# A change to a kernel

A Trainium2 kernel in Tile. Each change is traced through the code before it is run; then its result is given, and at the end why.

## The inputs

From the reference program:

~~~python
kernel_name = 'mk_macaron_d1_jaxref_r4_a535d3'
~~~

The reference program's inputs, by name, type and shape:

~~~text
L0_attn_x: float32 [1, 4096, 256]
L0_attn_WQ: float32 [16, 16, 256]
L0_attn_WK: float32 [16, 16, 256]
L0_attn_WV: float32 [16, 16, 256]
L0_attn_WO: float32 [16, 256, 16]
L0_ffn_W_exp: float32 [256, 1024]
L0_ffn_b_exp: float32 [1024]
L0_ffn_up_weights: float32 [10, 512, 2, 2]
L0_ffn_up_bias: float32 [1024]
L0_ffn_down_weights: float32 [10, 512, 2, 2]
L0_ffn_W_con: float32 [1024, 256]
L0_ffn_b_con: float32 [256]
L0_ffn_down_bias: float32 [256]
~~~

## The kernel

This version passes the check below.

~~~python
from contextlib import ExitStack
import numpy as np
import concourse.bass as bass
import concourse.tile as tile
from concourse import mybir
from concourse._compat import with_exitstack
F32 = mybir.dt.float32
F32R = mybir.dt.float32r
BF16 = mybir.dt.bfloat16
AF = mybir.ActivationFunctionType
ALU = mybir.AluOpType
AX = mybir.AxisListType
P = 128
D = 256
HID = 1024
NH = 16
CH = 512
NST = 10
NEG = -1.0e30
LEAD = 24
PMD = 2.0
PND = 2.5
LFRAC = 0.6
NK = 6
NXT = 5
LASTF = 0.0
AVH = 3
NS = 3
@with_exitstack
def kernel_body(
    ctx: ExitStack,
    tc: tile.TileContext,
    x: bass.AP,
    wexp: bass.AP,
    wcon: bass.AP,
    bfly: bass.AP,
    upb: bass.AP,
    brow: bass.AP,
    wproj: bass.AP,
    cmat: bass.AP,
    cmask: bass.AP,
    out: bass.AP,
):
    nc = tc.nc
    NCH = x.shape[0] // CH
    cpool = ctx.enter_context(tc.tile_pool(name="cpool", bufs=1))
    dpool = ctx.enter_context(tc.tile_pool(name="dpool", bufs=1, space=bass.MemoryType.DRAM))
    ps = ctx.enter_context(tc.tile_pool(name="ps", bufs=1, space=bass.MemoryType.PSUM))
    psav = ctx.enter_context(tc.tile_pool(name="psav", bufs=1, space=bass.MemoryType.PSUM))
    def bank(name, tag="x", dt=F32):
        return ps.tile([P, CH], dt, tag=tag, name=name, bufs={"x": 7 - NS, "s": NS}[tag])
    tables = {"cur": None, "last": {}, "n": 0}
    def after(ins, others, reason):
        for o in others:
            tc.add_manual_dep(
                ins.ins, o.ins.name, mybir.DependencyInfo(mybir.DependencyClass.NoSync, mybir.DependencyReason.DATA), reason=reason
            )
    def act(ins, table=None):
        if table is None:
            return ins
        if tables["cur"] != table:
            tables["prev"] = tables["last"].get(tables["cur"], [])[-24:]
            tables["last"][table] = []
            tables["cur"] = table
        after(ins, tables["prev"], "table")
        tables["last"][table].append(ins)
        return ins
    ident = cpool.tile([P, P], F32, tag="ident", name="ident")
    identb = cpool.tile([P, P], BF16, tag="identb", name="identb")
    mask = cpool.tile([P, CH], F32, tag="mask", name="mask")
    hb = cpool.tile([P, D], F32, tag="hb", name="hb")
    mhalf = cpool.tile([P, 4], F32, tag="mhalf", name="mhalf")
    ones = cpool.tile([3, 4, CH], BF16, tag="ones", name="ones")
    beff = cpool.tile([P, 8], F32, tag="beff", name="beff")
    wup_h = cpool.tile([P, 2, HID], F32R, tag="wup_h", name="wup_h")
    wup_l = cpool.tile([P, 2, HID], F32R, tag="wup_l", name="wup_l")
    wdn_h = cpool.tile([P, 8, D], F32R, tag="wdn_h", name="wdn_h")
    wdn_l = cpool.tile([P, 8, D], F32R, tag="wdn_l", name="wdn_l")
    wp_h = cpool.tile([P, 4, 2, D], F32R, tag="wp_h", name="wp_h")
    wp_l = cpool.tile([P, 4, 2, D], F32R, tag="wp_l", name="wp_l")
    avb = [psav.tile([P, CH], F32, tag=f"av{i}", name=f"av{i}") for i in range(1)]
    kd = [[dpool.tile([96, 8, CH], BF16, tag=f"kd{c}_{h}", name=f"kd{c}_{h}") for h in range(2)] for c in range(NCH)]
    qd = [[dpool.tile([96, 8, CH], BF16, tag=f"qd{c}_{h}", name=f"qd{c}_{h}") for h in range(2)] for c in range(NCH)]
    vd = [dpool.tile([P, 4, 4, 4, 17], F32, tag=f"vd{c}", name=f"vd{c}") for c in range(NCH)]
    w0 = ctx.enter_context(tc.tile_pool(name="w0", bufs=1))
    def xhatT(src, name):
        st = w0.tile([P, 4, 6], F32, tag="st", name=f"st{name}", bufs=2)
        mv = w0.tile([P, 4, 2], F32, tag="mv", name=f"mv{name}", bufs=2)
        ve = w0.tile([P, 4], F32, tag="ve", name=f"ve{name}", bufs=2)
        rs = w0.tile([P, 4], F32, tag="rs", name=f"rs{name}", bufs=2)
        xh = w0.tile([P, 4, D], F32, tag="xh", name=f"xh{name}", bufs=1)
        for t in range(4):
            nc.vector.bn_stats(st[:, t, :], src[:, t, :])
            nc.vector.bn_aggr(mv[:, t, :], st[:, t, :])
        nc.gpsimd.tensor_scalar(ve, mv[:, :, 1], 1e-5, None, op0=ALU.add)
        nc.gpsimd.tensor_tensor(rs, ve, mhalf, ALU.pow)
        yield 0.0, 3.4
        for t in range(4):
            nc.vector.tensor_scalar(
                xh[:, t, :], src[:, t, :], mv[:, t, 0:1], rs[:, t : t + 1], op0=ALU.subtract, op1=ALU.mult
            )
        yield 0.0, 1.6
        return (yield from transpose_split(xh, name))
    def transpose_split(src, name):
        th = w0.tile([P, 2, CH], F32R, tag="th", name=f"th{name}", bufs=2)
        tl = w0.tile([P, 2, CH], F32R, tag="tl", name=f"tl{name}", bufs=2)
        for kc in range(2):
            pp = bank(f"ptr{name}{kc}")
            for t in range(4):
                nc.tensor.transpose(pp[:, t * P : (t + 1) * P], src[:, t, kc * P : (kc + 1) * P], ident)
            act(nc.scalar.activation(th[:, kc, :], pp, AF.Identity))
            nc.vector.tensor_tensor(tl[:, kc, :], pp, th[:, kc, :].bitcast(F32), ALU.subtract)
            yield 0.45, 0.0
        yield 0.0, 1.5
        return th, tl
    def prod3(dst, lhs, rhs):
        n = 0
        for kc in range(2):
            for a, b in ((0, 0), (0, 1), (1, 0)):
                nc.tensor.matmul(dst, lhs[a](kc), rhs[b](kc), start=(n == 0), stop=(n == 5))
                n += 1
    def ffn(th, tl, dst, name):
        yb = [bank(f"yb{name}{i}") for i in range(2)]
        def down(m, gh, gl):
            for t in range(4):
                o = yb[t // 2][:, (t % 2) * D : (t % 2 + 1) * D]
                tk = slice(t * P, (t + 1) * P)
                for i, (g, w) in enumerate(((gh, wdn_h), (gh, wdn_l), (gl, wdn_h))):
                    nc.tensor.matmul(
                        o,
                        g[:, tk],
                        w[:, m, :],
                        start=(m == 0 and t % 2 == 0 and i == 0),
                        stop=(m == 7 and t % 2 == 1 and i == 2),
                        skip_group_check=True,
                    )
        pend = []
        for m in range(8):
            pu = bank(f"pu{name}{m}", "x")
            ms = slice(m * P, (m + 1) * P)
            prod3(
                pu,
                [lambda k: wup_h[:, k, ms], lambda k: wup_l[:, k, ms]],
                [lambda k: th[:, k, :], lambda k: tl[:, k, :]],
            )
            g32 = w0.tile([P, CH], F32, tag="g32", name=f"g32{name}{m}", bufs=2)
            gh = w0.tile([P, CH], F32R, tag="gh", name=f"gh{name}{m}", bufs=3)
            gl = w0.tile([P, CH], F32R, tag="gl", name=f"gl{name}{m}", bufs=3)
            act(nc.scalar.activation(gh, pu, AF.Gelu, bias=beff[:, m : m + 1]), "gelu")
            act(nc.scalar.activation(g32, pu, AF.Gelu, bias=beff[:, m : m + 1]), "gelu")
            nc.gpsimd.tensor_tensor(gl, g32, gh.bitcast(F32), ALU.subtract)
            pend.append((m, gh, gl))
            if m == 4:
                nc.gpsimd.tensor_tensor(dst, dst, hb.unsqueeze(1).broadcast_to([P, 4, D]), ALU.add)
            yield 1.3, 0.0
            if len(pend) == 3:
                down(*pend.pop(0))
                yield 1.3, 0.0
        for p in pend:
            down(*p)
            yield 1.3, 0.0
        for i in range(2):
            dv = dst[:, 2 * i : 2 * i + 2, :]
            nc.vector.tensor_tensor(dv, yb[i].rearrange("p (t d) -> p t d", t=2), dv, ALU.add)
        yield "done"
        yield 0.0, 1.0
    x1s = {}
    def part_a(c):
        n = f"a{c}"
        xt = w0.tile([P, 4, D], F32, tag="x", name=f"x{n}", bufs=NXT)
        nc.sync.dma_start(xt, x[c * CH : (c + 1) * CH, :].rearrange("(t p) d -> p t d", p=P))
        yield 0.0, 0.0
        th, tl = yield from xhatT(xt, n)
        yield "head"
        x1 = x1s[c] = xt
        yield from ffn(th, tl, x1, n)
        th, tl = yield from xhatT(x1, n + "b")
        xs = [lambda k: th[:, k, :], lambda k: tl[:, k, :]]
        for j in range(2):
            for half in range(2):
                pq = bank(f"pq{n}{j}{half}")
                hs = slice(half * P, (half + 1) * P)
                prod3(pq, [lambda k: wp_h[:, j, k, hs], lambda k: wp_l[:, j, k, hs]], xs)
                pt = w1.tile([P, 3, CH], BF16, tag="pt", name=f"pt{n}{j}{half}", bufs=2)
                r1 = w1.tile([P, CH], F32, tag="r1", name=f"r1{n}{j}{half}", bufs=2)
                act(nc.scalar.activation(pt[:, 0, :], pq, AF.Identity))
                nc.vector.tensor_tensor(r1, pq, pt[:, 0, :], ALU.subtract)
                act(nc.scalar.activation(pt[:, 1, :], r1, AF.Identity))
                nc.gpsimd.tensor_tensor(pt[:, 2, :], r1, pt[:, 1, :], ALU.subtract)
                d = (qd, kd)[j][c][half]
                dv = d[0:96].rearrange("(r k) h q -> (k h) r q", k=16)
                if j == 1:
                    nc.sync.dma_start(dv[:, 0:3, :], pt)
                    nc.sync.dma_start(dv[:, 3:5, :], pt[:, 0:2, :])
                    nc.sync.dma_start(dv[:, 5, :], pt[:, 0, :])
                else:
                    nc.sync.dma_start(dv[:, 0:3, :], pt[:, 0:1, :].broadcast_to([P, 3, CH]))
                    nc.sync.dma_start(dv[:, 3:5, :], pt[:, 1:2, :].broadcast_to([P, 2, CH]))
                    nc.sync.dma_start(dv[:, 5, :], pt[:, 2, :])
                yield 1.3, 0.3
        vs = w1.tile([P, 4, 4, 4, 17], F32, tag="vs", name=f"vs{n}", bufs=1)
        nc.gpsimd.memset(vs[:, :, :, :, 16], 1.0)
        for i in range(2):
            pv = bank(f"pv{n}{i}")
            for tt in range(2):
                t = 2 * i + tt
                tk = slice(t * P, (t + 1) * P)
                o = pv[:, tt * D : (tt + 1) * D]
                k = 0
                for kc in range(2):
                    for a, b in ((th, wp_h), (th, wp_l), (tl, wp_h)):
                        nc.tensor.matmul(
                            o, a[:, kc, tk], b[:, 2, kc, :], start=(tt == 0 and k == 0), stop=(tt == 1 and k == 5), skip_group_check=True
                        )
                        k += 1
                act(
                    nc.scalar.activation(
                        vs[:, :, t, :, 0:16], o.rearrange("p (g h v) -> p g h v", g=4, h=4), AF.Identity
                    )
                )
            yield 1.4, 0.3
        nc.sync.dma_start(vd[c], vs)
        yield 0.0, 0.0
    attns = {}
    def part_c(c):
        n = f"c{c}"
        th, tl = yield from transpose_split(attns.pop(c), n)
        x1 = x1s.pop(c)
        x2 = x1
        for i in range(2):
            po = bank(f"po{n}{i}")
            for tt in range(2):
                t = 2 * i + tt
                tk = slice(t * P, (t + 1) * P)
                o = po[:, tt * D : (tt + 1) * D]
                k = 0
                for kc in range(2):
                    for a, b in ((th, wp_h), (th, wp_l), (tl, wp_h)):
                        nc.tensor.matmul(
                            o, a[:, kc, tk], b[:, 3, kc, :], start=(tt == 0 and k == 0), stop=(tt == 1 and k == 5), skip_group_check=True
                        )
                        k += 1
            nc.vector.tensor_tensor(
                x2[:, 2 * i : 2 * i + 2, :], po.rearrange("p (t d) -> p t d", t=2), x1[:, 2 * i : 2 * i + 2, :], ALU.add
            )
            yield 1.4, 0.3
        th, tl = yield from xhatT(x2, n + "b")
        yield "head"
        yield from ffn(th, tl, x2, n)
        nc.sync.dma_start(out[c * CH : (c + 1) * CH, :].rearrange("(t p) d -> p t d", p=P), x2)
        yield 0.0, 0.0
    kring = []
    kpos = [0]
    qtiles = {}
    def load_k(c, g, kc, which):
        kt = kring[kpos[0] % NK]
        kpos[0] += 1
        h0 = (g % 2) * 4
        nc.sync.dma_start(kt[0:96], kd[kc][g // 2][:, h0 : h0 + 4, :])
        return kt
    def s_stream(c, g):
        qt = w1.tile([99, 4, CH], BF16, tag="qt", name=f"qt{c}_{g}", bufs=3)
        h0 = (g % 2) * 4
        nc.sync.dma_start(qt[0:96], qd[c][g // 2][:, h0 : h0 + 4, :])
        qtiles[c, g] = qt
        mx = w1.tile([P, 4, 4, NCH], F32, tag="mx", name=f"mx{c}_{g}", bufs=2)
        for kc in range(c + 1):
            kt = load_k(c, g, kc, "s")
            for t in range(4):
                for h in range(4):
                    sp = bank(f"s{c}_{g}_{kc}_{t}_{h}", "s")
                    w = CH if kc < c else (t + 1) * P
                    nc.tensor.matmul(sp[:, :w], qt[0:96, h, t * P : (t + 1) * P], kt[0:96, h, :w], start=True, stop=True)
                    if kc < c:
                        nc.vector.tensor_reduce(out=mx[:, t, h, kc : kc + 1], in_=sp, axis=AX.X, op=ALU.max)
                    else:
                        jk = w1.tile([P, CH], BF16, tag="jk", name="jk", bufs=3)
                        nc.vector.tensor_tensor_reduce(
                            out=jk[:, :w],
                            in0=sp[:, :w],
                            in1=mask[:, CH - w : CH],
                            scale=1.0,
                            scalar=NEG,
                            op0=ALU.add,
                            op1=ALU.max,
                            accum_out=mx[:, t, h, kc : kc + 1],
                        )
                    yield
        nm = w1.tile([P, 4, 4], F32, tag="nm", name=f"nm{c}_{g}", bufs=2)
        r1 = w1.tile([P, 4, 4], F32, tag="nr1", name=f"nr1{c}_{g}", bufs=2)
        mp = w1.tile([P, 4, 3, 4], BF16, tag="mp", name=f"mp{c}_{g}", bufs=2)
        if c == 0:
            nc.gpsimd.tensor_scalar(nm, mx[:, :, :, 0], -1.0, None, op0=ALU.mult)
        else:
            nc.vector.tensor_reduce(out=nm, in_=mx[:, :, :, : c + 1], axis=AX.X, op=ALU.max, negate=True)
        nc.gpsimd.tensor_copy(mp[:, :, 0, :], nm)
        nc.gpsimd.tensor_tensor(r1, nm, mp[:, :, 0, :], ALU.subtract)
        nc.gpsimd.tensor_copy(mp[:, :, 1, :], r1)
        nc.gpsimd.tensor_tensor(mp[:, :, 2, :], r1, mp[:, :, 1, :], ALU.subtract)
        def rows():
            pm = bank(f"pm{c}_{g}", "x", BF16)
            for t in range(4):
                nc.tensor.transpose(pm[:12, t * P : (t + 1) * P], mp[:, t].rearrange("p r h -> p (r h)"), identb)
            mt = w1.tile([12, CH], BF16, tag="mt", name=f"mt{c}_{g}", bufs=2)
            act(nc.scalar.activation(mt, pm[:12, :], AF.Identity))
            for r in range(3):
                nc.sync.dma_start(qt[96 + r : 97 + r, :, :], mt[4 * r : 4 * r + 4, :])
        defer(PMD, ("pm", c, g), rows)
        yield
    def st_stream(c, g):
        qt = qtiles.pop((c, g))
        av = avb[(4 * c + g) % len(avb)]
        nkb = 4 * (c + 1)
        kt = vt = None
        def avmm(kb, ptiles, vt):
            off = max(0, kb - 4 * c) * P
            for h in range(4):
                nc.tensor.matmul(
                    av[32 * h : 32 * h + 17, off:],
                    vt[:, kb % 4, h, :],
                    ptiles[h][:, : CH - off],
                    start=(kb == 0),
                    stop=(kb == nkb - 1),
                    tile_position=(0, 32 * h),
                    skip_group_check=True,
                )
        pend = None
        for kb in range(nkb):
            kc = kb // 4
            if kb % 4 == 0:
                kt = load_k(c, g, kc, "t")
                vt = w1.tile([P, 4, 4, 17], F32, tag="vt", name=f"vt{c}_{g}_{kc}", bufs=3)
                nc.sync.dma_start(vt, vd[kc][:, g])
            off = max(0, kb - 4 * c) * P
            w = CH - off
            pts = []
            for h in range(4):
                sp = bank(f"st{c}_{g}_{kb}_{h}", "x")
                nc.tensor.matmul(
                    sp[:, :w], kt[:, h, (kb % 4) * P : (kb % 4 + 1) * P], qt[:, h, off:], start=True, stop=True
                )
                pt = w1.tile([P, CH], F32, tag="p", name=f"p{c}_{g}_{kb}_{h}", bufs=8)
                act(nc.scalar.activation(pt[:, :w], sp[:, :w], AF.Exp, scale=0.25), "exp")
                if kb >= 4 * c:
                    nc.gpsimd.affine_select(pt[:, :P], pt[:, :P], [[1, P]], ALU.is_ge, 0.0, base=0, channel_multiplier=-1)
                pts.append(pt)
                if h == AVH and pend is not None:
                    yield 0.43
                    avmm(*pend)
                    yield 0.91
                elif h != 0 and h != 2:
                    yield 0.43
            pend = (kb, pts, vt)
        avmm(*pend)
        yield 0.91
        ev = w1.tile([P, CH], F32, tag="ev", name=f"ev{c}_{g}", bufs=2)
        act(nc.scalar.activation(ev, av, AF.Identity))
        def normalize():
            if g == 0:
                attns[c] = w1.tile([P, 4, D], F32, tag="attn", name=f"attn{c}", bufs=2)
            pn = bank(f"pn{c}_{g}")
            for t in range(4):
                nc.tensor.transpose(pn[:, t * P : (t + 1) * P], ev[:, t * P : (t + 1) * P], ident)
            pv = pn.rearrange("p (t h v) -> p t h v", t=4, h=4)
            rc = w1.tile([P, 4, 4], F32, tag="rc", name=f"rc{c}_{g}", bufs=2)
            nc.vector.reciprocal(rc, pv[:, :, :, 16])
            nc.vector.tensor_tensor(
                attns[c][:, :, g * 64 : (g + 1) * 64].rearrange("p t (h v) -> p t h v", h=4),
                pv[:, :, :, 0:16],
                rc.unsqueeze(3).broadcast_to([P, 4, 4, 16]),
                ALU.mult,
            )
        defer(PND, ("pn", c, g), normalize)
        yield 0.0
    now = [0.0]
    deferred = []
    def defer(delay, key, fn):
        deferred.append((now[0] + delay, key, fn))
    def flush(match=None):
        for d in list(deferred):
            if d[0] <= now[0] or (match is not None and match(d[1])):
                deferred.remove(d)
                d[2]()
    groups = [(c, g) for c in range(NCH) for g in range(4)]
    s_units = [16 * (c + 1) + 1 for c, _ in groups]
    def s_all():
        for c, g in groups:
            yield from s_stream(c, g)
    s_iter = s_all()
    s_done = 0
    def s_to(pos):
        nonlocal s_done
        while s_done < pos:
            if next(s_iter, "end") == "end":
                s_done = 1 << 30
            else:
                s_done += 1
    class Lane:
        def __init__(self, gen, start=None):
            self.gen, self.start = gen, start
            self.ready, self.state = 0.0, "new"
        def step(self):
            if self.state == "new":
                self.state = "head"
                if self.start:
                    self.start()
            elif self.state == "at_ffn":
                self.state = "ffn"
            try:
                k = next(self.gen)
            except StopIteration:
                self.state = "end"
                return
            if k == "head":
                self.state = "at_ffn"
            elif k == "done":
                self.state = "tail"
            else:
                now[0] += k[0]
                self.ready = now[0] + k[1]
    def drive(lanes, goal, tick=lambda: None):
        while not goal():
            busy = any(f.state == "ffn" for f in lanes)
            free = [f for f in lanes if f.state != "end" and not (f.state == "at_ffn" and busy)]
            ready = [f for f in free if f.ready <= now[0]]
            if not ready:
                now[0] = min(f.ready for f in free)
                continue
            heads = [f for f in ready if f.state in ("new", "head")]
            (heads or ready)[0].step()
            flush()
            tick()
    fa = [Lane(part_a(c)) for c in range(NCH)]
    fc = [
        Lane(part_c(c), lambda c=c: flush(lambda k: k[0] == "pn" and k[1] == c))
        for c in range(NCH)
    ]
    with tc.tile_pool(name="prep", bufs=1) as prep, tc.tile_pool(name="prep2", bufs=2) as prep2:
        sel = prep.tile([P, 7, 2, P], F32, tag="sel", name="sel")
        bf = prep.tile([P, 2, NST, 8, 2], F32, tag="bf", name="bf")
        we = prep.tile([P, 8, D + 1], F32, tag="we", name="we")
        wc = prep.tile([P, 8, D], F32, tag="wc", name="wc")
        ub = prep.tile([P, 8], F32, tag="ub", name="ub")
        wp = prep.tile([P, 4, 2, D], F32, tag="wp", name="wp")
        br = prep.tile([P, 2, D], F32, tag="br", name="br")
        nc.sync.dma_start(bf, bfly)
        nc.sync.dma_start(sel, cmat[:, P:].rearrange("p (t b q) -> p t b q", t=7, b=2))
        nc.sync.dma_start(wc, wcon)
        nc.sync.dma_start(we, wexp)
        nc.sync.dma_start(ident, cmat[:, :P])
        fa[0].step()
        nc.sync.dma_start(ub, upb)
        nc.sync.dma_start(br[:, 0, :], brow[0:1, :].broadcast_to([P, D]))
        nc.sync.dma_start(br[:, 1, :], brow[1:2, :].broadcast_to([P, D]))
        nc.sync.dma_start(wp, wproj)
        nc.sync.dma_start(mask, cmask)
        nc.gpsimd.memset(mhalf, -0.5)
        nc.gpsimd.memset(ones, 1.0)
        for a in avb:
            nc.vector.memset(a, 0.0)
        def chain(w, order):
            up = order[0] == 0
            cur = prep2.tile([P, 8, P], F32, tag=f"t{w}", name=f"t{w}_0")
            nc.vector.tensor_copy(cur[:, :, 0:2], bf[:, w, order[0], :, :])
            n = 2
            for t in order[1:]:
                new = prep2.tile([P, 8, P], F32, tag=f"t{w}", name=f"t{w}_{t}")
                for b in range(2):
                    pp = bank("pp", "sx"[w])
                    pv = pp[:, : 8 * n].rearrange("p (c j) -> p c j", c=8)
                    nc.tensor.matmul(pv, sel[:, t, b, :], cur[:, :, :n], start=True, stop=True)
                    o = new[:, :, b * n : (b + 1) * n] if up else new[:, :, b : b + 2 * n - 1 : 2]
                    nc.vector.tensor_tensor(o, pv, bf[:, w, t, :, b : b + 1].broadcast_to([P, 8, n]), ALU.mult)
                cur = new
                n *= 2
            return cur
        def cross(src, dst, n, w, t):
            s = 1 << (t - 7)
            for c in range(8):
                b = (c >> (t - 7)) & 1
                tmp = prep2.tile([P, D + 1], F32, tag=f"tb{w}", name="tb", bufs=4)
                nc.scalar.activation(tmp[:, :n], src[:, c, :n], AF.Copy, scale=bf[:, w, t, c, b : b + 1])
                nc.vector.scalar_tensor_tensor(
                    dst[:, c, :n], src[:, c ^ s, :n], bf[:, w, t, c, 1 - b : 2 - b], tmp[:, :n], op0=ALU.mult, op1=ALU.add
                )
        tup = chain(0, [6, 5, 4, 3, 2, 1, 0])
        tdn = chain(1, [0, 1, 2, 3, 4, 5, 6])
        u = prep.tile([P, 8, D + 1], F32, tag="u", name="u")
        for c in range(8):
            pp = bank("pu", "s")
            nc.tensor.matmul(pp[:, : D + 1], tup[:, c, :], we[:, c, :], start=True, stop=True)
            nc.scalar.activation(u[:, c, :], pp[:, : D + 1], AF.Identity)
        cross(u, we, D + 1, 0, 7)
        cross(we, u, D + 1, 0, 8)
        cross(u, we, D + 1, 0, 9)
        u = we
        nc.vector.tensor_tensor(beff, u[:, :, D], ub, ALU.add)
        for m4 in range(2):
            for kc in range(2):
                pp = bank("pt", "s")
                for j in range(4):
                    nc.tensor.transpose(pp[:, j * P : (j + 1) * P], u[:, 4 * m4 + j, kc * P : (kc + 1) * P], ident)
                sl = slice(m4 * CH, (m4 + 1) * CH)
                nc.scalar.activation(wup_h[:, kc, sl], pp, AF.Identity)
                nc.vector.tensor_tensor(wup_l[:, kc, sl], pp, wup_h[:, kc, sl].bitcast(F32), ALU.subtract)
        drive(fa[:1], lambda: fa[0].state == "at_ffn")
        v = prep.tile([P, 8, D], F32, tag="v", name="v")
        cross(wc, v, D, 1, 9)
        cross(v, wc, D, 1, 8)
        cross(wc, v, D, 1, 7)
        for c in range(8):
            pp = bank("pd", "s")
            nc.tensor.matmul(pp[:, :D], tdn[:, c, :], v[:, c, :D], start=True, stop=True)
            wt = prep2.tile([P, D], F32, tag="wt", name="wt")
            nc.scalar.activation(wt, pp[:, :D], AF.Copy, scale=0.5)
            nc.scalar.activation(wdn_h[:, c, :], pp[:, :D], AF.Copy, scale=0.5)
            nc.gpsimd.tensor_tensor(wdn_l[:, c, :], wt, wdn_h[:, c, :].bitcast(F32), ALU.subtract)
        hb2 = prep.tile([P, D], F32, tag="hb2", name="hb2")
        nc.vector.tensor_tensor(hb2, br[:, 0, :], br[:, 1, :], ALU.add)
        nc.vector.tensor_scalar_mul(hb, hb2, 0.5)
        nc.vector.tensor_copy(identb, ident)
        drive(fa[:2], lambda: fa[0].state in ("tail", "end"))
        for j in range(4):
            nc.scalar.activation(wp_h[:, j], wp[:, j], AF.Identity)
            nc.gpsimd.tensor_tensor(wp_l[:, j], wp[:, j], wp_h[:, j].bitcast(F32), ALU.subtract)
    w1 = ctx.enter_context(tc.tile_pool(name="w1", bufs=1))
    for i in range(NK):
        kt = w1.tile([99, 4, CH], BF16, tag=f"kt{i}", name=f"kt{i}")
        nc.sync.dma_start(kt[96:99], ones)
        kring.append(kt)
    if NCH > 1:
        drive(fa[:2], lambda: fa[0].state == "end" and fa[1].state in ("tail", "end"))
    else:
        drive(fa[:1], lambda: fa[0].state == "end")
    s_to(s_units[0])
    queue = []
    for c in range(NCH):
        queue.append([fa[1], fa[2]] if c == 0 and NCH > 2 else [fa[1]] if c == 0 and NCH > 1 else [])
        if c >= 1:
            queue[c].append(fc[c - 1])
            if c + 2 < NCH:
                queue[c].append(fa[c + 2])
    A_COST, C_COST = 36.0, 27.0
    s_start = 0
    pend = []
    for i, (c, g) in enumerate(groups):
        if g == 0:
            pend += queue[c]
            t_fill = sum(C_COST if f in fc else A_COST for f in pend) - (27.0 if c == 0 else 0.0)
            done = 0.0
            total = 4 * (4 * (c + 1) * 1.78)
            el = 0.0 if c + 1 < NCH else -total * LASTF
        if g == 2 and c + 1 < NCH:
            drive(pend, lambda: fa[c + 1].state == "end")
        s_start += s_units[i]
        nxt = s_units[i + 1] if i + 1 < len(groups) else 0
        s_to(s_start)
        flush(lambda k: k == ("pm", c, g))
        lead = min(LEAD, LFRAC * nxt)
        span = total / 4 + t_fill / 4
        eg = 0.0
        t0 = now[0]
        def s_adv():
            f = min(1.0, max((now[0] - t0) / span, eg / (total / 4)))
            s_to(s_start + nxt * f + lead)
        for cost in st_stream(c, g):
            now[0] += cost
            el += cost
            eg += cost
            flush()
            s_adv()
            while pend and done < t_fill * el / (total if el <= total else el):
                free = [f for f in pend if f.ready <= now[0] and f.state != "end"]
                if free and free[0] is not pend[0]:
                    free = [f for f in free if f.state in ("new", "head")]
                if not free:
                    break
                f = free[0]
                if f.state == "at_ffn" and len(pend) > 1 and pend[1].state in ("new", "head"):
                    if pend[1].ready <= now[0]:
                        f = pend[1]
                    else:
                        break
                t1 = now[0]
                f.step()
                done += now[0] - t1
                flush()
                s_adv()
                while f.state == "ffn":
                    t1 = now[0]
                    f.step()
                    done += now[0] - t1
                    flush()
                    s_adv()
                pend = [f for f in pend if f.state != "end"]
    flush(lambda k: True)
    drive(pend + [fc[NCH - 1]], lambda: fc[NCH - 1].state == "end")
def _layout(i):
    f = np.float32
    g = lambda n: np.asarray(i[n])
    x = g("L0_attn_x")[0]
    we = np.concatenate([g("L0_ffn_W_exp").T, g("L0_ffn_b_exp")[:, None]], 1).reshape(8, P, D + 1).transpose(1, 0, 2)
    wc = g("L0_ffn_W_con").reshape(8, P, D).transpose(1, 0, 2)
    def scal(w, transposed):
        i = np.arange(HID)
        o = np.empty((NST, HID, 2), w.dtype)
        for t in range(NST):
            s = 1 << t
            k = (i // (2 * s)) * s + i % s
            r = (i >> t) & 1
            for b in range(2):
                o[t, :, b] = w[t, k, b, r] if transposed(t) else w[t, k, r, b]
        return o.reshape(NST, 8, P, 2).transpose(2, 0, 1, 3)
    bfly = np.stack(
        [scal(g("L0_ffn_up_weights"), lambda t: t < 7), scal(g("L0_ffn_down_weights"), lambda t: t >= 7)], 1
    )
    upb = g("L0_ffn_up_bias").reshape(8, P).T
    brow = np.stack([g("L0_ffn_b_con"), g("L0_ffn_down_bias")])
    qk = lambda w: w.reshape(2, 8, 16, D).transpose(3, 0, 2, 1).reshape(D, D)
    wv = g("L0_attn_WV").reshape(D, D).T
    wo = g("L0_attn_WO").transpose(0, 2, 1).reshape(D, D)
    wproj = np.stack([qk(g("L0_attn_WQ")), qk(g("L0_attn_WK")), wv, wo]).reshape(4, 2, P, D).transpose(2, 0, 1, 3)
    eye = np.eye(P, dtype=f)
    i = np.arange(P)
    sel = [eye[:, (i & ~(1 << t)) | (b << t)] for t in range(7) for b in range(2)]
    cmat = np.concatenate([eye] + sel, 1)
    cmask = np.zeros((P, CH), f)
    cmask[:, CH - P :] = np.where(np.arange(P)[None, :] <= np.arange(P)[:, None], 0.0, NEG)
    r = dict(x=x, wexp=we, wcon=wc, bfly=bfly, upb=upb, brow=brow, wproj=wproj, cmat=cmat, cmask=cmask)
    return {k: np.ascontiguousarray(v) for k, v in r.items()}
def kernel(**inputs):
    import concourse.bacc as _bacc
    from concourse.bass_utils import run_bass_kernel_spmd as _run
    nc = _bacc.Bacc("TRN2", target_bir_lowering=False, num_devices=1)
    arrays, args = {}, []
    for name, a in _layout(inputs).items():
        arrays[f"in_{name}"] = a
        args.append(nc.dram_tensor(f"in_{name}", a.shape, mybir.dt.from_np(a.dtype), kind="ExternalInput").ap())
    shape = arrays["in_x"].shape
    args.append(nc.dram_tensor("out", shape, F32, kind="ExternalOutput").ap())
    with tile.TileContext(nc) as tc:
        kernel_body(tc, *args)
    r = _run(nc, [arrays], core_ids=[0])
    return r.results[0]["out"].reshape(1, *shape)
~~~

## The check

Each version is built for the chip and then run in the instruction-level simulator with its race detector on. The run must end, and the outputs must be finite and agree with the reference within bounds. A version can fail by a data race, a semaphore race, a deadlock, NaN or inf, wrong values, a read of memory that it has not written, or a refusal by the build. The simulator fills memory that was never written with NaN and refuses most reads of bytes that still belong to an earlier tile. Tile gives a tile its slot at its first write; tiles of one tag take their slots in the order in which the code first writes them, while other ready work may be reordered; a deadlock over slots is found when the kernel is built.

## Change 1, to the kernel above

~~~diff
--- before.py
+++ after.py
@@ -19,6 +19,8 @@
 NEG = -1.0e30
 LEAD = 24
 PMD = 2.0
+SRATE = 0.6
+NPRE = 3
 PND = 2.5
 LFRAC = 0.6
 NK = 6
@@ -102,6 +104,7 @@
         yield 0.0, 1.6
         return (yield from transpose_split(xh, name))
     def transpose_split(src, name):
+        yield "want"
         th = w0.tile([P, 2, CH], F32R, tag="th", name=f"th{name}", bufs=2)
         tl = w0.tile([P, 2, CH], F32R, tag="tl", name=f"tl{name}", bufs=2)
         for kc in range(2):
@@ -150,6 +153,8 @@
             act(nc.scalar.activation(g32, pu, AF.Gelu, bias=beff[:, m : m + 1]), "gelu")
             nc.gpsimd.tensor_tensor(gl, g32, gh.bitcast(F32), ALU.subtract)
             pend.append((m, gh, gl))
+            if m == 7:
+                slots[0] -= 1
             if m == 4:
                 nc.gpsimd.tensor_tensor(dst, dst, hb.unsqueeze(1).broadcast_to([P, 4, D]), ALU.add)
             yield 1.3, 0.0
@@ -165,6 +170,7 @@
         yield "done"
         yield 0.0, 1.0
     x1s = {}
+    slots = [0]
     def part_a(c):
         n = f"a{c}"
         xt = w0.tile([P, 4, D], F32, tag="x", name=f"x{n}", bufs=NXT)
@@ -220,6 +226,7 @@
                 )
             yield 1.4, 0.3
         nc.sync.dma_start(vd[c], vs)
+        slots[0] -= 1
         yield 0.0, 0.0
     attns = {}
     def part_c(c):
@@ -244,6 +251,7 @@
                 x2[:, 2 * i : 2 * i + 2, :], po.rearrange("p (t d) -> p t d", t=2), x1[:, 2 * i : 2 * i + 2, :], ALU.add
             )
             yield 1.4, 0.3
+        slots[0] -= 1
         th, tl = yield from xhatT(x2, n + "b")
         yield "head"
         yield from ffn(th, tl, x2, n)
@@ -381,10 +389,14 @@
             if d[0] <= now[0] or (match is not None and match(d[1])):
                 deferred.remove(d)
                 d[2]()
-    groups = [(c, g) for c in range(NCH) for g in range(4)]
+    phases = [[(c, g) for g in range(4) for c in range(min(2, NCH))]]
+    phases += [[(c, g) for g in range(4)] for c in range(2, NCH)]
+    groups = [x for p in phases for x in p]
     s_units = [16 * (c + 1) + 1 for c, _ in groups]
+    pend = []
     def s_all():
         for c, g in groups:
+            drive(pend, lambda: fa[c].state == "end")
             yield from s_stream(c, g)
     s_iter = s_all()
     s_done = 0
@@ -396,9 +408,11 @@
             else:
                 s_done += 1
     class Lane:
-        def __init__(self, gen, start=None):
+        def __init__(self, gen, left, start=None):
             self.gen, self.start = gen, start
+            self.left = left
             self.ready, self.state = 0.0, "new"
+            self.want, self.wanted = False, 0
         def step(self):
             if self.state == "new":
                 self.state = "head"
@@ -406,33 +420,49 @@
                     self.start()
             elif self.state == "at_ffn":
                 self.state = "ffn"
+            if self.want:
+                self.want = False
+                self.wanted += 1
+                slots[0] += 1
             try:
                 k = next(self.gen)
             except StopIteration:
                 self.state = "end"
                 return
-            if k == "head":
+            if k == "want":
+                self.want = True
+            elif k == "head":
                 self.state = "at_ffn"
             elif k == "done":
                 self.state = "tail"
             else:
                 now[0] += k[0]
+                self.left -= k[0]
                 self.ready = now[0] + k[1]
+    def may(f, lanes):
+        if f.state == "end" or f.ready > now[0]:
+            return False
+        if f.state == "at_ffn" and any(o.state == "ffn" for o in lanes):
+            return False
+        if not f.want:
+            return True
+        if slots[0] >= 2:
+            return False
+        before = lanes[: lanes.index(f)]
+        return slots[0] == 0 or not any(o.state == "tail" and o.wanted < 2 for o in before)
     def drive(lanes, goal, tick=lambda: None):
         while not goal():
-            busy = any(f.state == "ffn" for f in lanes)
-            free = [f for f in lanes if f.state != "end" and not (f.state == "at_ffn" and busy)]
-            ready = [f for f in free if f.ready <= now[0]]
+            ready = [f for f in lanes if may(f, lanes)]
             if not ready:
-                now[0] = min(f.ready for f in free)
+                now[0] = min(f.ready for f in lanes if f.state != "end" and f.ready > now[0])
                 continue
             heads = [f for f in ready if f.state in ("new", "head")]
             (heads or ready)[0].step()
             flush()
             tick()
-    fa = [Lane(part_a(c)) for c in range(NCH)]
+    fa = [Lane(part_a(c), 31.0) for c in range(NCH)]
     fc = [
-        Lane(part_c(c), lambda c=c: flush(lambda k: k[0] == "pn" and k[1] == c))
+        Lane(part_c(c), 26.0, lambda c=c: flush(lambda k: k[0] == "pn" and k[1] == c))
         for c in range(NCH)
     ]
     with tc.tile_pool(name="prep", bufs=1) as prep, tc.tile_pool(name="prep2", bufs=2) as prep2:
@@ -528,73 +558,79 @@
         kt = w1.tile([99, 4, CH], BF16, tag=f"kt{i}", name=f"kt{i}")
         nc.sync.dma_start(kt[96:99], ones)
         kring.append(kt)
-    if NCH > 1:
-        drive(fa[:2], lambda: fa[0].state == "end" and fa[1].state in ("tail", "end"))
-    else:
-        drive(fa[:1], lambda: fa[0].state == "end")
+    since = [None]
+    def early():
+        if fa[0].state != "end":
+            return
+        if since[0] is None:
+            since[0] = now[0]
+        n = s_units[0] if fa[min(1, NCH - 1)].state != "end" else sum(s_units[:2])
+        s_to(min(n, int((now[0] - since[0]) / SRATE)))
+    n = min(NPRE, NCH)
+    drive(fa[:n], lambda: fa[0].state == "end" and fa[n - 1].state in ("tail", "end"), early)
+    pend += [f for f in fa[:n] if f.state != "end"]
     s_to(s_units[0])
-    queue = []
-    for c in range(NCH):
-        queue.append([fa[1], fa[2]] if c == 0 and NCH > 2 else [fa[1]] if c == 0 and NCH > 1 else [])
-        if c >= 1:
-            queue[c].append(fc[c - 1])
-            if c + 2 < NCH:
-                queue[c].append(fa[c + 2])
-    A_COST, C_COST = 36.0, 27.0
+    i = 0
     s_start = 0
-    pend = []
-    for i, (c, g) in enumerate(groups):
-        if g == 0:
-            pend += queue[c]
-            t_fill = sum(C_COST if f in fc else A_COST for f in pend) - (27.0 if c == 0 else 0.0)
-            done = 0.0
-            total = 4 * (4 * (c + 1) * 1.78)
-            el = 0.0 if c + 1 < NCH else -total * LASTF
-        if g == 2 and c + 1 < NCH:
-            drive(pend, lambda: fa[c + 1].state == "end")
-        s_start += s_units[i]
-        nxt = s_units[i + 1] if i + 1 < len(groups) else 0
-        s_to(s_start)
-        flush(lambda k: k == ("pm", c, g))
-        lead = min(LEAD, LFRAC * nxt)
-        span = total / 4 + t_fill / 4
-        eg = 0.0
-        t0 = now[0]
-        def s_adv():
-            f = min(1.0, max((now[0] - t0) / span, eg / (total / 4)))
-            s_to(s_start + nxt * f + lead)
-        for cost in st_stream(c, g):
-            now[0] += cost
-            el += cost
-            eg += cost
-            flush()
-            s_adv()
-            while pend and done < t_fill * el / (total if el <= total else el):
-                free = [f for f in pend if f.ready <= now[0] and f.state != "end"]
-                if free and free[0] is not pend[0]:
-                    free = [f for f in free if f.state in ("new", "head")]
-                if not free:
-                    break
-                f = free[0]
-                if f.state == "at_ffn" and len(pend) > 1 and pend[1].state in ("new", "head"):
-                    if pend[1].ready <= now[0]:
-                        f = pend[1]
-                    else:
-                        break
+    for p, members in enumerate(phases):
+        last = p + 1 == len(phases)
+        if p == 0:
+            pend += fa[n:4]
+        else:
+            pend += [fc[p]] if p > 1 else fc[:2]
+            pend += fa[p + 3 : p + 4]
+        t_fill = sum(f.left for f in pend)
+        done = 0.0
+        total = sum(4 * (c + 1) * 1.78 for c, _ in members)
+        el = -total * LASTF if last else 0.0
+        for c, g in members:
+            s_start += s_units[i]
+            i += 1
+            nxt = s_units[i] if i < len(groups) else 0
+            s_to(s_start)
+            flush(lambda k: k == ("pm", c, g))
+            lead = min(LEAD, LFRAC * nxt)
+            share = 4 * (c + 1) * 1.78
+            span = share * (1 + t_fill / total)
+            eg = 0.0
+            t0 = now[0]
+            def s_adv():
+                f = min(1.0, max((now[0] - t0) / span, eg / share))
+                s_to(s_start + nxt * f + lead)
+            def put(f):
+                nonlocal done
                 t1 = now[0]
                 f.step()
                 done += now[0] - t1
                 flush()
                 s_adv()
-                while f.state == "ffn":
-                    t1 = now[0]
-                    f.step()
-                    done += now[0] - t1
-                    flush()
-                    s_adv()
-                pend = [f for f in pend if f.state != "end"]
+            for cost in st_stream(c, g):
+                now[0] += cost
+                el += cost
+                eg += cost
+                flush()
+                s_adv()
+                while pend and done < t_fill * el / max(total, el):
+                    free = [f for f in pend if may(f, pend)]
+                    if free and free[0] is not pend[0]:
+                        free = [f for f in free if f.state in ("new", "head")]
+                    if not free:
+                        break
+                    f = free[0]
+                    if f.state == "at_ffn" and len(pend) > 1 and pend[1].state in ("new", "head"):
+                        if may(pend[1], pend):
+                            f = pend[1]
+                        elif pend[1].ready > now[0]:
+                            break
+                    put(f)
+                    while f.state == "ffn":
+                        put(f)
+                    pend[:] = [f for f in pend if f.state != "end"]
     flush(lambda k: True)
-    drive(pend + [fc[NCH - 1]], lambda: fc[NCH - 1].state == "end")
+    pend.append(fc[NCH - 1])
+    if NCH == 2:
+        pend.insert(0, fc[0])
+    drive(pend, lambda: all(f.state == "end" for f in pend))
 def _layout(i):
     f = np.float32
     g = lambda n: np.asarray(i[n])
~~~

### Trace

1. The diff, hunk by hunk.
- Constants `SRATE`, `NPRE` are added.
- `transpose_split` gains `yield "want"` before tags `th`, `tl` (bufs=2) and before its `ptr` banks (tag `x`, 7-3=4 slots).
- `ffn` at `m == 7`, the end of `part_a` and the middle of `part_c` do `slots[0] -= 1`; `slots = [0]` is new.
- `groups` is reordered by `phases`: chunks 0 and 1 interleave by g. `pend` moves up; `s_all` calls `drive(pend, ...)`.
- `Lane` gains `left`, `want`, `wanted`; `may` is new; `drive` uses it. The lane lists get costs.
- The start-up drive becomes `fa[:n]` with n = min(3, NCH) and the tick `early`.
- The main loop runs over phases and the tail drive changes. No pool tag, shape or operand is new.

2. Names. Is `pend` or `n` captured wrongly? `ffn` and `st_stream` bind their own `pend`; `early` binds its own `n`; the outer `n` is not reassigned after the drive; `put` declares `nonlocal done`. `pend[:] = ...` keeps the list that `s_all` sees. Closed.

3. Attention order. (0,g) and (1,g) alternate in phase 0, so attn0 and attn1 fill the two `attn` slots. fc[0] and fc[1] join in phase 1, after every `st_stream` of phase 0, and `start` flushes that chunk's `pn`. attn2 is first written at normalize (2,0), about 21 cost units into phase 1; fc[0]'s transposes are due within its first 4 units. No fault here.

4. `qt` has 3 slots. With (0,0) current, s_start = 17, nxt = 33, lead = min(24, 19.8), so s may go to 17+33+19.8, that is 70. Boundaries are 17, 50, 67, so (1,1) starts as a fourth `qt`. It waits for the st matmuls of (0,0). Can those need something behind it? They use tags `x`, `p`, `vt`; only `pm(1,0)` and `pm(0,1)` can precede them in `x`, and both belong to groups that have a slot. `pm(1,1)` needs position 100, reached only under st (0,1) or later. So this is a wait, not a cycle.

5. `kring` holds 6 tiles. Under st (0,0), s passes at most the loads at 17, 33, 50 and 67: at most four loads after the t load, so the t tile is not overwritten before its last use. Towards chunk 3, under (2,3), s goes from about 24 to 89 past its start: loads at 32, 48, 65, 81, four again. Fits.

6. Can `slots` stall `drive` itself? Each lane wants twice and gives back twice; a holder in head, ffn or tail can always step, and one at `at_ffn` steps when no lane is in ffn. The Python loop ends. That says nothing of the slots that are not counted, though.

7. `xh` has `bufs=1`. It is written by the `tensor_scalar` of `xhatT`, then `yield 0.0, 1.6`, then `yield "want"`, and only after the want is granted do the transposes read it. Before the change the reads followed at the lane's next step. Question: can a second lane write `xh` between, and trace its transposes first? The number of chunks follows from the inputs: `x` has 4096 rows and CH = 512, so NCH = 8. The run by hand takes NCH >= 3.

8. State at the start-up drive. The prep drive over `fa[:2]` stops when fa[0] reports "done": fa[0] is in tail with wanted = 1, its first slot returned at m = 7. fa[1], which got its want while fa[0] was in state "ffn", is `at_ffn` and holds one: slots[0] = 1. fa[2] is new. Set now = 0.
- now 0: fa[2] is a head, so it steps first: DMA, then bn_stats, ready 3.4. fa[0]: `yield 0.0, 1.0`, ready 1.0. fa[1] enters ffn, m = 0, now 1.3.
- 1.3: fa[0] enters its second `xhatT`, ready 4.7. fa[1] does m = 1, m = 2, now 3.9.
- 3.9: fa[2] (head, ready) writes xh of a2, ready 5.5. fa[1] does a down, now 5.2.
- 5.2: fa[0] writes xh of a0b, ready 6.8. fa[1] does m = 3, now 6.5.
- 6.5: fa[2] yields "want". `may(fa[2])`: slots[0] = 1, and the lanes before it contain fa[0], `o.state == "tail" and o.wanted < 2`: refused. fa[1] goes on, now 7.8.
- 7.8: fa[0] yields "want"; `may(fa[0])`: slots[0] = 1, nothing before it: granted. It traces `ptra0b0` and its transposes.
- fa[2] stays refused while slots[0] = 2; its `ptra20` transposes come later.

9. What that order means. In tag `xh`, a2 is first written before a0b. With one slot, a0b's write needs a2's release, which needs the transposes of a2. Those are the first writes of `ptra20` and `ptra21` in tag `x`. In tag `x`, `ptra0b0` comes before them in code order, and its first write is a transpose of a0b's `xh`. So: xh a0b waits for xh a2, which waits for `ptra20`, which waits its turn behind `ptra0b0`, which waits for xh a0b. Do free banks break it? No: the hold is the order of first writes within the tag, not the count of 4. Reordering other ready work does not help either, since each edge is a slot order or a data dependence. Tag `th` repeats the same order.

10. Does timing shift avoid it? The step sequence is fixed by `now`, which is computed in Python, so it is the same every build. fa[0]'s "done" leaves its `ready` in the past, and fa[1]'s readiness lies far behind, as the ffn lasts about 20.8 units. The interleaving of step 8 stands. The `slots` count guards `th` and `tl`, but lets the earlier lane pass a later one that already sits on `xh`.

11. Weighing. Steps 2 to 6 leave no fault. The cycle of step 9 lies before any attention group, holds for three or more chunks, and does not depend on the schedule; it should surface when the kernel is built. The Trainium skill does not deal with this; the slot rules settle it. With two chunks only, `fa[2]` would not exist, but here there are eight. Forecast: a deadlock over the single `xh` slot.

Verdict before the run: it deadlocks (chance of passing: 8 in 100).

### Result

The version deadlocked.

~~~text
DeadlockException: Deadlock detected!
Tile xa5_7434 (needed by I-7435, InstDMACopy from kernel.py::177) is waiting for a slot of tag 'x' of pool 'w0' (bufs=5); all of that tag's slots are held by xa0_141, xa1_525, xa2_792, xa3_1727, xa4_4543.
Tile vsa1_1505 (needed by I-1506, InstMemset from kernel.py::208) is waiting for a slot of tag 'vs' of pool 'w1' (bufs=1); all of that tag's slots are held by vsa0_1066.
Tile xha0b_828 (needed by I-881, InstTensorScalarPtr from kernel.py::101) is waiting for a slot of tag 'xh' of pool 'w0' (bufs=1); all of that tag's slots are held by xha2_798.
If the tiles on a line above must be live at the same time, raise bufs= for their tag or give some of them another tag.
  line 677, in kernel: with tile.TileContext(nc) as tc:
~~~

## Trying a fix

Step 9 found it: `xha0b_828` waits for the one `xh` slot (bufs=1) that `xha2_798` holds. The repair must grant the want before `xh` and its statistics are written, and this one provides as many `xh` slots as `slots` admits: two.

~~~diff
--- before.py
+++ after.py
@@ -87,9 +87,10 @@
     w0 = ctx.enter_context(tc.tile_pool(name="w0", bufs=1))
     def xhatT(src, name):
+        yield "want"
         st = w0.tile([P, 4, 6], F32, tag="st", name=f"st{name}", bufs=2)
         mv = w0.tile([P, 4, 2], F32, tag="mv", name=f"mv{name}", bufs=2)
         ve = w0.tile([P, 4], F32, tag="ve", name=f"ve{name}", bufs=2)
         rs = w0.tile([P, 4], F32, tag="rs", name=f"rs{name}", bufs=2)
-        xh = w0.tile([P, 4, D], F32, tag="xh", name=f"xh{name}", bufs=1)
+        xh = w0.tile([P, 4, D], F32, tag="xh", name=f"xh{name}", bufs=2)
         for t in range(4):
             nc.vector.bn_stats(st[:, t, :], src[:, t, :])
@@ -105,5 +106,4 @@
         return (yield from transpose_split(xh, name))
     def transpose_split(src, name):
-        yield "want"
         th = w0.tile([P, 2, CH], F32R, tag="th", name=f"th{name}", bufs=2)
         tl = w0.tile([P, 2, CH], F32R, tag="tl", name=f"tl{name}", bufs=2)
@@ -232,4 +232,5 @@
     def part_c(c):
         n = f"c{c}"
+        yield "want"
         th, tl = yield from transpose_split(attns.pop(c), n)
         x1 = x1s.pop(c)
~~~

A refused lane now holds no `st`, `mv`, `ve`, `rs` or `xh`, and the two granted lanes find two slots in each of those tags and in `th` and `tl`. The second `xh` adds 4 KiB per partition to about 200 KiB of tiles, inside the roughly 208 KiB usable. Wants are held longer, which shifts the later interleaving; an order fault in `attn`, `x` or `qt` that the first deadlock hid remains the main risk. Chance of passing: 64 in 100.

The patched version passed the check.

The run confirms that the four edits, in three hunks, together remove the deadlock, in the check and not on a chip. The patch cures the fault. It gives up the statistics of a refused lane, which could run ahead of its want. "must grant the want before `xh` and its statistics" says too much: only `xh` is in the cycle, and `st` to `rs` have two slots. No run tested the second `xh` slot alone.

## Why change 1 failed

The deciding rule is a settled rule of Tile, not of a skill page: tiles of one tag are first written in code order, so a slot's release must not depend on a write that, in another tag's order, comes behind a write which itself waits for that slot. Before the change no gate stood between the write of `xh` and its transposes, and the start-up drive ran only `fa[:2]`, so no third lane could write `xh` while `fa[0]` was in its tail.

On a chip. The build stops while the instructions are being ordered, so no program exists and nothing reaches a chip.

The trace in hindsight. Steps 7 to 9 decided it: a gate between the write and the read of the single `xh`, then the order run by hand. Recounted, the times 3.9, 5.2, 6.5 and 7.8 hold, as do the sum of 69.8 that step 4 rounds to 70 and the two wants against two returns per lane in step 6.

Steps 4 and 7 each hold a false sentence. Step 4: "only `pm(1,0)` and `pm(0,1)` can precede them in `x`" leaves out the filling `part_a` lanes, whose `ptr`, `yb`, `pu`, `pq` and `pv` tiles share that tag; those need no `qt`, so the wait is still no cycle. Step 7: "the reads followed at the lane's next step"; only the four transposes of `kc` 0 did, and the four of `kc` 1 came a step later, after `yield 0.45, 0.0`. The finding does not rest on either.

Step 7's eight chunks agree with `xa5` in the message. Step 3's timing of `fc[0]` was assumed; the patched version keeps that phase order and passes.

To carry over. When a lane scheduler gains a gate, check whether refused lanes can already hold all the slots of a tag, as one lane does with `bufs=1`, and whether a lane let past them needs such a slot while coming first in another tag's write order.
